# A change to a kernel

A Trainium2 kernel in raw Bass. Each change is traced through the code before it is run; then its result is given, and at the end why.

## The inputs

From the reference program:

~~~python
kernel_name = 'mk_flamingo_gated_d1_seqx_r8_8a1ce5'
~~~

The reference program's inputs, by name, type and shape:

~~~text
x: float32 [128, 64, 128]
ctx_1024: float32 [128, 64, 128]
g_xattn: float32 [1]
g_ffn: float32 [1]
L0_xattn_Wq: float32 [128, 128]
L0_xattn_Wk: float32 [128, 128]
L0_xattn_Wv: float32 [128, 128]
L0_xattn_Wp: float32 [128, 128]
L0_xattn_bp: float32 [128]
L0_ffn_gate_kernel: float32 [128, 8]
L0_ffn_w0_kernel: float32 [8, 128, 256]
L0_ffn_w1_kernel: float32 [8, 128, 256]
L0_ffn_wo_kernel: float32 [8, 256, 128]
~~~

## The kernel

This version passes the check below. Parts that the changes do not touch are left out, as marked.

~~~python
from contextlib import ExitStack
import concourse.bass as bass
from concourse import mybir
F32 = mybir.dt.float32
BF16 = mybir.dt.bfloat16
F32R = mybir.dt.float32r
U32 = mybir.dt.uint32
ALU = mybir.AluOpType
ACT = mybir.ActivationFunctionType
AX_X = mybir.AxisListType.X
P = 128
NB, S, D = 128, 64, 128
H, DH = 16, 8
NT = NB * S // P
PAIRS = H // 2
E, HID = 8, 256
ET = 2 * P
CAP = NT * P + ET
SPARE = E // 2
ZROWS = E * CAP + SPARE * ET
ROW = D + 2
EARLY = 3 * NT // 4
NFULL = 2 * EARLY * P // ET - (E - 1)
NET = (2 * NT + E - 1 + 1) // 2
NEARLY = (2 * EARLY + E - 1 + 1) // 2
PIECES = 2 * (NET - NFULL)
NTAB = NFULL + PIECES
SEG = 3 * E
NOWHERE = 2 * NT * P
EPS = 1e-5
SCALE = float(DH) ** -0.5
VW = 2 * (DH + 1)
VPAD = 64
VROW = (PAIRS - 1) * VW + VPAD
HALF = H // 2 * S
XW = D + E
class Tile:
    def __init__(self, unroll, turn, k):
        self.unroll, self.turn, self.k = unroll, turn, k
        self.val = k if turn is None else unroll * turn + k
    @property
    def lap(self):
        return self.k // self.unroll + (0 if self.turn is None else self.turn)
    def buf(self, n):
        return self.k % n
    def __add__(self, n):
        return Tile(self.unroll, self.turn, self.k + n)
class Pipeline:
    def __init__(self, tiles, behind, ahead, unroll, steady, turns):
        self.tiles, self.unroll, self.steady, self.turns = tiles, unroll, steady, turns
        self.first, self.last = -ahead, tiles - 1 + behind
    def at(self, step, off):
        turn, u = step
        if turn is None:
            return Tile(self.unroll, None, u + off) if 0 <= u + off < self.tiles else None
        return Tile(self.unroll, turn, self.steady + u + off)
    def run(self, eng, body, since=None, until=None):
        for t in range(self.first if since is None else since, self.steady):
            body((None, t))
        with eng.Fori(0, self.turns) as turn:
            for u in range(self.unroll):
                body((turn, u))
        for t in range(self.steady + self.unroll * self.turns, (self.last if until is None else until) + 1):
            body((None, t))
ATT_PE = Pipeline(NT, behind=2, ahead=5, unroll=8, steady=6, turns=5)
ATT_DVE = Pipeline(NT, behind=2, ahead=5, unroll=8, steady=7, turns=5)
ATT_ACT = Pipeline(NT, behind=6, ahead=1, unroll=8, steady=11, turns=5)
ATT_POOL = Pipeline(NT, behind=5, ahead=5, unroll=8, steady=10, turns=5)
EXPERTS = Pipeline(NET, behind=1, ahead=2, unroll=8, steady=18, turns=2)
SCATTERS = Pipeline(NET, behind=1, ahead=2, unroll=8, steady=26, turns=3)
CHUNK = 4
NCHUNK, CHUNKS_EARLY = NT // CHUNK, EARLY // CHUNK
COMBINE_AT = NET + 1 - CHUNKS_EARLY
def static(step, n):
    return step[0] is None and step[1] == n
def wait_for(eng, sem, t, back=0, per=1, part=None):
    v = per * (t.val - back) + (per if part is None else part + 1)
    if isinstance(v, int) and v <= 0:
        return
    eng.wait_ge(sem, v)
def wait_slot(eng, sems, t, per, back=0):
    n = len(sems)
    lap = t.k // n + (0 if t.turn is None else t.turn * (t.unroll // n))
    v = per * (lap + 1 - back // n)
    if isinstance(v, int) and v <= 0:
        return
    eng.wait_ge(sems[t.buf(n)], v)
def carry(eng):
    eng.nop(nofuse=True)
def flamingo_block(nc, A, out):
    with ExitStack() as ctx:
        def sb(name, shape, dt=F32):
            return ctx.enter_context(nc.sbuf_tensor(name, shape, dt))
        def ps(name, banks=1):
            return ctx.enter_context(nc.psum_tensor(name, [P, banks, 512] if banks > 1 else [P, 512], F32))
        def sem(name):
            return ctx.enter_context(nc.semaphore(name))
        xres = sb("xres", [P, NT, D])
        cring = sb("cring", [P, 4, D])
        xring = sb("xring", [P, 4, D])
        x1r = sb("x1r", [P, 4, XW])
        ident = sb("ident", [P, P])
        minus = sb("minus", [P, P], F32R)
        wnat = sb("wnat", [P, 4, D])
        wT = sb("wT", [P, 3, D])
        wTg = sb("wTg", [P, XW])
        idg = sb("idg", [P, XW])
        cosT = sb("cosT", [P, D])
        sinT = sb("sinT", [P, D])
        hmask = sb("hmask", [P, 4])
        gcol = sb("gcol", [P, 2])
        tg = sb("tg", [P, 2])
        bp = sb("bp", [P, D])
        bpc = sb("bpc", [P, 1])
        bpg = sb("bpg", [P, XW])
# ... lines 116 to 122 left out
        st1, st2 = sb("st1", [P, 2, 6]), sb("st2", [P, 2, 6])
# ... lines 124 to 140 left out
        zp = sb("zp", [P, 4, 2, ROW])
        top = sb("top", [P, 4, 8])
        idx = sb("idx", [P, 4, 8], U32)
# ... lines 144 to 151 left out
        before = sb("before", [P, 4, E], BF16)
# ... lines 153 to 161 left out
        psO = ps("psO")
# ... lines 163 to 166 left out
        minus_ready = sem("minus_ready")
        wT_ps, wT_sb, tanh_ready, bias_ready = sem("wT_ps"), sem("wT_sb"), sem("tanh_ready"), sem("bias_ready")
        logit_ps, logit_ready, bpc_in = sem("logit_ps"), sem("logit_ready"), sem("bpc_in")
        wp_in, turns_in, wp_ps = sem("wp_in"), sem("turns_in"), sem("wp_ps")
        st1_done, mv1_done, ve_done, rs_done, nm_done = sem("st1_done"), sem("mv1_done"), sem("ve_done"), sem("rs_done"), sem("nm_done")
        xc_ps, xc_sb = sem("xc_ps"), sem("xc_sb")
        q_ps, kv_ps, q_sb, rope_done = sem("q_ps"), sem("kv_ps"), sem("q_sb"), sem("rope_done")
        v9_done, kT_ps, k_sb = sem("v9_done"), sem("kT_ps"), sem("k_sb")
        s_ps, mx_done = [sem(f"s_ps{h}") for h in range(2)], [sem(f"mx_done{h}") for h in range(2)]
        shift_ps, exp_done = [sem(f"shift_ps{h}") for h in range(2)], [sem(f"exp_done{h}") for h in range(2)]
        p_ps, p_sb = [sem(f"p_ps{h}") for h in range(2)], [sem(f"p_sb{h}") for h in range(2)]
        pv_ps, rden_done, on_done = sem("pv_ps"), sem("rden_done"), sem("on_done")
        oT_ps, oT_sb, attn_ps, x1_done = sem("oT_ps"), sem("oT_sb"), sem("attn_ps"), sem("x1_done")
        st2_done, mv2_done, wq_step, gate_ps, gate_ready, wo_ready = sem("st2_done"), sem("mv2_done"), sem("wq_step"), sem("gate_ps"), sem("gate_ready"), sem("wo_ready")
        zn_done, lg_sb = sem("zn_done"), sem("lg_sb")
        kvr_done, top_done, idf_done = sem("kvr_done"), sem("top_done"), sem("idf_done")
        oh_done, gap_done, gaps_done, egap_done, chosen_done = sem("oh_done"), sem("gap_done"), sem("gaps_done"), sem("egap_done"), sem("chosen_done")
        before_done, place_ps = sem("before_done"), sem("place_ps")
        weight_done, place_done, hit_done, dest_done = sem("weight_done"), sem("place_done"), sem("hit_done"), sem("dest_done")
        tok_done, route_ready, pad_ready, spare_out = sem("tok_done"), sem("route_ready"), sem("pad_ready"), sem("spare_out")
        row_out = [sem(f"row_out{i}") for i in range(4)]
        x1_out = [sem(f"x1_out{i}") for i in range(2)]
        pad = sb("pad", [P, 2, ROW])
        cnt = sb("cnt", [P, E])
        ntu = sb("ntu", [P, 2, E], U32)
        early = sb("early", [P, 2, E], U32)
        ntf = sb("ntf", [P, E])
        ecnt = sb("ecnt", [P, E])
        ecu = sb("ecu", [P, 2, E], U32)
        ecf = sb("ecf", [P, E])
        seg_len = sb("seg_len", [P, SEG])
        seg_row = sb("seg_row", [P, SEG + 1])
        seg_step = sb("seg_step", [P, SEG])
        seg_end = sb("seg_end", [P, SEG])
# ... lines 201 to 233 left out
        def one(ap, t):
            return ap[:, t.val, :] if isinstance(t.val, int) else ap[:, bass.ds(t.val, 1), :].squeeze(1)
        def two(ap, t):
            return ap[:, t.val:t.val + 2, :] if isinstance(t.val, int) else ap[:, bass.ds(t.val, 2), :]
        def rows_in(eng, t):
            if t.turn is None and t.k == 0:
                eng.wait_ge(first_in, 32)
            else:
                wait_for(eng, tiles_in, t + (1 - t.buf(2)), per=16)
        def pad_list(eng, e):
            row = eng.value_load(padrow[0:1, e:e + 1], min_val=0, max_val=ZROWS - ET)
            eng.dma_start(lists[bass.ds(row, ET), :].rearrange("(p h) c -> p h c", h=2), pad[:, :, :]).then_inc(filled, 16)
        def late(t):
            return t.turn is None and t.k >= NFULL
        def entry(t, h):
            if late(t):
                k = NFULL + 2 * (t.k - NFULL) + h
                return slice(k, k + 1)
            return slice(t.val, t.val + 1) if isinstance(t.val, int) else bass.ds(t.val, 1)
        def rows_there(eng, t):
            if late(t):
                slot = range(t.buf(8), t.k + 1, 8)
                eng.wait_ge(z_in[t.buf(8)], sum(32 if n >= NFULL else 16 for n in slot))
            else:
                wait_slot(eng, z_in, t, 16)
        def expert(eng, t, h=0):
            return eng.value_load(table[0:1, 0, entry(t, h)], min_val=0, max_val=E - 1)
        yy = sb("yy", [P, 4, CHUNK, 2, D])
        y_in = [sem(f"y_in{i}") for i in range(4)]
        sum_done, total_done, out_done = sem("sum_done"), sem("total_done"), sem("out_done")
        EARLY_READY, LATE_READY = 11, 23
        r_d = results.rearrange("(c i p j) d -> p c i (j d)", j=2, i=CHUNK, p=P)
        xr_c = xres[:, :, :].rearrange("p (c i) d -> p c i d", i=CHUNK)
        o_c = o_d.rearrange("p (c i) d -> p c i d", i=CHUNK)
        with nc.Block() as block:
            @block.sync
            def _(sp):
                def scattered(t):
                    wait_for(sp, ve_done, t, back=-4)
                def load_ready(t):
                    wait_for(sp, tiles_in, t, back=1, per=16)
                    carry(sp)
                    wait_for(sp, xc_ps, t + 1, back=4)
                    wait_for(sp, st1_done, t + 1, back=4)
                def load(t):
                    carry(sp)
                    sp.dma_start(xring[:, t.buf(4):t.buf(4) + 2, :], two(x_d, t)).then_inc(tiles_in, 16)
                    sp.dma_start(cring[:, t.buf(4):t.buf(4) + 2, :], two(c_d, t)).then_inc(tiles_in, 16)
                def keep(t):
                    carry(sp)
                    sp.dma_start(two(xres, t), x1r[:, t.buf(4):t.buf(4) + 2, 0:D]).then_inc(x1_out[t.buf(4) // 2], 16)
                sp.dma_start(wnat[:, 0, :], A["L0_xattn_Wq"]).then_inc(wq_in, 16)
                sp.dma_start(xring[:, 0, :], x_d[:, 0, :]).then_inc(first_in, 16)
                sp.dma_start(cring[:, 0, :], c_d[:, 0, :]).then_inc(first_in, 16)
                sp.dma_start(cosT[:, :], A["rope_cos"]).then_inc(turns_in, 16)
                sp.dma_start(sinT[:, :], A["rope_sin"]).then_inc(turns_in, 16)
                sp.dma_start(xring[:, 1, :], x_d[:, 1, :]).then_inc(tiles_in, 16)
                sp.dma_start(cring[:, 1, :], c_d[:, 1, :]).then_inc(tiles_in, 16)
                sp.dma_start(hmask[:, :], A["head_mask"]).then_inc(tables_in, 16)
                sp.dma_start(gatew[:, :], A["L0_ffn_gate_kernel"]).then_inc(gate_in, 16)
                sp.dma_start(gcol[:, 0:1], A["g_xattn"].unsqueeze(0).broadcast_to([P, 1])).then_inc(gains_in, 16)
                sp.dma_start(gcol[:, 1:2], A["g_ffn"].unsqueeze(0).broadcast_to([P, 1])).then_inc(gains_in, 16)
                sp.dma_start(bp[:, :], A["L0_xattn_bp"].unsqueeze(0).broadcast_to([P, D])).then_inc(bpc_in, 16)
                sp.dma_start(bpc[:, :], A["L0_xattn_bp"].unsqueeze(1)).then_inc(bpc_in, 16)
                for t in range(2, 8, 2):
                    load_ready(Tile(4, None, t))
# ... lines 300 to 302 left out
                for e in range(E):
                    sp.dma_start(wo[:, e, :, :], A["L0_ffn_wo_kernel"][e].rearrange("(k h) d -> h k d", k=2)).then_inc(experts_in, 16)
                sp.wait_ge(e_const, 8)
                for n in range(SPARE):
                    sp.dma_start(lists[E * CAP + n * ET:E * CAP + (n + 1) * ET, :].rearrange("(p h) c -> p h c", h=2), pad[:, :, :]).then_inc(spare_out, 16)
                with sp.Fori(2, NT // 4) as turn:
                    for u in (0, 2):
                        wait_for(sp, x1_done, Tile(4, turn, u - 7))
                        carry(sp)
                        load_ready(Tile(4, turn, u))
                        scattered(Tile(4, turn, u - 7))
                        load(Tile(4, turn, u))
                        keep(Tile(4, turn, u - 8))
                def take(t):
                    rows = [sp.value_load(table[0:1, 1, entry(t, h)], min_val=0, max_val=ZROWS - (P if late(t) else ET))
                            for h in range(2 if late(t) else 1)]
                    wait_slot(sp, y_out, t, 32, back=8)
                    carry(sp)
                    if t.turn is not None or t.k >= 8:
                        wait_for(sp, y_sb, t, back=6)
                    carry(sp)
                    carry(sp)
                    if late(t):
                        for h in range(2):
                            sp.dma_start(zin[:, t.buf(8), h, :], lists[bass.ds(rows[h], P), :]).then_inc(z_in[t.buf(8)], 16)
                    else:
                        sp.dma_start(zin[:, t.buf(8), :, :], lists[bass.ds(rows[0], ET), :].rearrange("(p h) c -> p h c", h=2)).then_inc(z_in[t.buf(8)], 16)
                def fetch(k):
                    if k >= 4:
                        sp.wait_ge(total_done, k - 3)
                    sp.dma_start(yy[:, k % 4, :, :, :].rearrange("p i j d -> p i (j d)"), r_d[:, k, :, :]).then_inc(y_in[k % 4], 16)
                def results_out(tiles):
                    for i, n in enumerate(y_out):
                        sp.wait_ge(n, 32 * len(range(i, tiles, 8)))
                wait_for(sp, x1_done, Tile(4, None, NT - 7))
                scattered(Tile(4, None, NT - 7))
                keep(Tile(4, None, NT - 8))
                sp.wait_ge(early_table, EARLY_READY)
                for n in row_out:
                    sp.wait_ge(n, 32 * (EARLY // 4))
                for t in (0, 1):
                    take(Tile(8, None, t))
                for t in range(NT - 6, NT, 2):
                    for n in (t + 8 - NT, t + 9 - NT):
                        take(Tile(8, None, n))
                    wait_for(sp, x1_done, Tile(4, None, t + 1))
                    if t < NT - 2:
                        scattered(Tile(4, None, t + 1))
                    keep(Tile(4, None, t))
                for t in range(8, 16):
                    take(Tile(8, None, t))
                for e in range(E):
                    take(Tile(8, None, 16 + e))
                    if e == 0:
                        sp.wait_ge(late_table, 2)
                    pad_list(sp, e)
                with sp.Fori(3, NFULL // 8) as turn:
                    for u in range(8):
                        take(Tile(8, turn, u))
                for t in range(NFULL // 8 * 8, NFULL):
                    take(Tile(8, None, t))
# ... lines 364 to 379 left out
            def _(pe):
                def places(t, into):
                    wait_for(pe, chosen_done, t)
                    wait_for(pe, before_done, t, back=1)
                    wait_for(pe, place_done, t, back=4)
                    pe.matmul(into[:, 384:384 + 4 * E], lower[:, :], chosen[:, :, :], start=True, stop=False)
                    pe.matmul(into[:, 384:384 + 4 * E], allone[:, :], before[:, :, :], start=False, stop=True).then_inc(place_ps, 4)
                def count(into):
                    pe.matmul(into[:, 416:416 + E], allone[:, :], before[:, 0, :], start=True, stop=True).then_inc(count_ps, 1)
                def busy(n, into):
                    for _ in range(n):
                        pe.transpose(into, ident[:, :], ident[:, :])
                def inputs_turned(t):
                    rows_in(pe, t)
                    wait_for(pe, k_sb, t, back=3)
                    pe.transpose(psX[:, 0:P], xring[:, t.buf(4), :], ident[:, :])
                    pe.transpose(psX[:, P:2 * P], cring[:, t.buf(4), :], ident[:, :]).then_inc(xc_ps, 1)
                def keys_values(t):
                    wait_for(pe, xc_sb, t)
                    wait_for(pe, rope_done, t, back=1)
                    wait_for(pe, on_done, t, back=4)
                    pe.matmul(psK[:, 0:2 * D], xcT[:, t.buf(8), P:2 * P], wT[:, 1:3, :], start=True, stop=True).then_inc(kv_ps, 1)
                def queries(t):
                    wait_for(pe, xc_sb, t)
                    wait_for(pe, oT_sb, t, back=3)
                    pe.matmul(psO[:, 0:P], wT[:, 0, :], xcT[:, t.buf(8), 0:P], start=True, stop=True).then_inc(q_ps, 1)
                def attention_step(s):
                    def scores(t, h):
# ... lines 408 to 413 left out
                    def shift(h):
                        for g in (2 * h, 2 * h + 1):
                            last = pe.matmul(psH[h][:, g % 2, 0:256], minus[:, :],
                                             mx[:, 4 * g:4 * g + 4].unsqueeze(2).broadcast_to([P, 4, S]),
                                             start=False, stop=True, skip_group_check=True)
                        last.then_inc(shift_ps[h], 1)
                    def turn(t, h):
                        for n in range(4):
                            o = 256 + n % 2 * P
                            into = psG[:, n * P:(n + 1) * P] if h else psH[0][:, n // 2, o:o + P]
                            last = pe.transpose(into, ex[:, t.buf(2), h, n * P:(n + 1) * P], ident[:, :])
                        last.then_inc(p_ps[h], 1)
# ... lines 426 to 437 left out
                    if t := ATT_PE.at(s, 0):
                        if u := ATT_PE.at(s, 3):
                            wait_for(pe, q_sb, u)
                        wait_for(pe, oT_sb, t)
                        pe.matmul(psO[:, 368:368 + XW], xcT[:, t.buf(8), 0:P], idg[:, :], start=True, stop=False, skip_group_check=True)
                        pe.matmul(psO[:, 368:368 + XW], oT[:, t.buf(2), :], wTg[:, :], start=False, stop=True, skip_group_check=True).then_inc(attn_ps, 1)
                    if t := ATT_PE.at(s, 2):
                        wait_for(pe, mx_done[1], t)
# ... lines 446 to 453 left out
                    if static(s, -4):
# ... lines 455 to 457 left out
                        pe.matmul(psG[:, 2 * E:3 * E], wnat[:, 3, :], gatec[:, :], start=True, stop=True)
                        pe.matmul(psG[:, 3 * E:4 * E], bpc[:, 0:1].broadcast_to([P, P]), gatec[:, :], start=True, stop=True).then_inc(logit_ps, 1)
                        busy(2, psH[1][:, 1, 256:384])
                    if t := ATT_PE.at(s, 5):
# ... lines 462 to 510 left out
                def rows_turned(s):
                    if t := EXPERTS.at(s, 2):
                        rows_there(pe, t)
                        wait_for(pe, ez_sb, t, back=2)
                        for h in range(2):
                            last = pe.transpose(psZ[t.buf(2)][:, h * P:(h + 1) * P], zin[:, t.buf(8), h, 0:D], ident[:, :])
                        last.then_inc(ez_ps, 1)
# ... lines 518 to 592 left out
            @block.scalar
            def _(act):
                act.dma_start(wnat[:, 1, :], A["L0_xattn_Wk"]).then_inc(weights_in, 16)
                act.dma_start(wnat[:, 2, :], A["L0_xattn_Wv"]).then_inc(weights_in, 16)
                act.dma_start(wnat[:, 3, :], A["L0_xattn_Wp"]).then_inc(wp_in, 16)
                def half_gaps(t):
                    wait_for(act, gaps_done, t)
                    wait_for(act, weight_done, t, back=4)
                    nc.scalar.activation(egap[:, :], gaps[:, :], ACT.Tanh, scale=0.5).then_inc(egap_done, 4)
                def normalised(t):
                    wait_for(act, nm_done, t + (0 if t.buf(2) else 1))
                    wait_slot(act, row_out, t, 32, back=4)
                    nc.scalar.activation(zp[:, t.buf(4), :, 0:D], x1r[:, t.buf(4), 0:D].unsqueeze(1).broadcast_to([P, 2, D]), ACT.Identity,
                                         scale=rs[:, t.buf(4) // 2, 2 + t.buf(2):3 + t.buf(2)],
                                         bias=nmr[:, t.buf(4) // 2, t.buf(2):t.buf(2) + 1]).then_inc(zn_done, 1)
                def attention_step(s):
                    def exponentials(t, h):
                        nc.scalar.activation(ex[:, t.buf(2), h, :].rearrange("p (g c) -> p g c", g=2), psH[h][:, :, 0:256],
                                             ACT.Exp, scale=rs[:, t.buf(4) // 2, t.buf(2):t.buf(2) + 1]).then_inc(exp_done[h], 1)
                    def probabilities(t, h):
                        if h:
                            nc.scalar.copy(pT[:, t.buf(2), 1, :], psG[:, :]).then_inc(p_sb[1], 1)
                        else:
                            nc.scalar.copy(pT[:, t.buf(2), 0, :].rearrange("p (g c) -> p g c", g=2),
                                           psH[0][:, :, 256:512]).then_inc(p_sb[0], 1)
                    if t := ATT_ACT.at(s, 1):
                        wait_for(act, xc_ps, t)
                        wait_for(act, attn_ps, t, back=8)
                        nc.scalar.copy(xcT[:, t.buf(8), :], psX[:, 0:2 * P]).then_inc(xc_sb, 1)
                    if t := ATT_ACT.at(s, -2):
                        wait_for(act, shift_ps[0], t)
                        wait_for(act, p_ps[0], t, back=2)
                        wait_for(act, rs_done, t + (0 if t.buf(2) else 1))
                        exponentials(t, 0)
                    if t := ATT_ACT.at(s, -2):
                        wait_for(act, shift_ps[1], t)
                        wait_for(act, p_ps[1], t, back=2)
                        wait_for(act, rs_done, t + (0 if t.buf(2) else 1))
                        exponentials(t, 1)
                    if t := ATT_ACT.at(s, -3):
                        wait_for(act, oT_ps, t)
                        wait_for(act, attn_ps, t, back=2)
                        nc.scalar.copy(oT[:, t.buf(2), :], psO[:, P:2 * P]).then_inc(oT_sb, 1)
                    if (t := ATT_ACT.at(s, -6)) and t.buf(4) == 3:
                        half_gaps(t)
                    if t := ATT_ACT.at(s, -2):
                        wait_for(act, p_ps[0], t)
                        wait_for(act, pv_ps, t, back=2)
                        probabilities(t, 0)
                    if t := ATT_ACT.at(s, -2):
                        wait_for(act, p_ps[1], t)
                        wait_for(act, pv_ps, t, back=2)
                        probabilities(t, 1)
                    if t := ATT_ACT.at(s, 0):
                        wait_for(act, q_ps, t)
                        wait_for(act, s_ps[0], t, back=2)
                        nc.scalar.copy(qT[:, t.buf(2), :], psO[:, 0:P]).then_inc(q_sb, 1)
                    if t := ATT_ACT.at(s, -1):
                        wait_for(act, kvr_done, t)
                        wait_for(act, pv_ps, t, back=4)
                        for b in range(2):
                            for c in range(2):
                                src = kvr[b * S:(b + 1) * S, t.buf(2), D:2 * D] \
                                    .rearrange("p (n c w) -> p n c w", c=2, w=DH)[:, :, c, :]
                                dst = v9[c * S:(c + 1) * S, t.buf(4), b, 0:PAIRS * VW] \
                                    .rearrange("p (n c w) -> p n c w", c=2, w=DH + 1)[:, :, c, 0:DH]
                                last = nc.scalar.copy(dst, src)
                        last.then_inc(v9_done, 1)
                    if (t := ATT_ACT.at(s, -6)) and not (s[0] is None and s[1] >= NT + 2):
                        normalised(t)
                    if s[0] is None and EARLY + 3 <= s[1] < EARLY + 3 + E:
                        e = s[1] - (EARLY + 3)
                        if e == 0:
                            act.wait_ge(experts_in, 16 * (2 + E))
                        nc.scalar.activation(wo[:, e, :, :], wo[:, e, :, :], ACT.Copy, scale=tg[:, 1:2]).then_inc(wo_ready, 1)
                def weights(s):
                    if t := EXPERTS.at(s, 2):
                        e = [expert(act, t, h) for h in range(2 if late(t) else 1)]
                        wait_for(act, b_ps, t, back=2)
                        for h, n in enumerate(e):
                            last = nc.scalar.copy(wcur[:, t.buf(2), h, :, :], w01[:, bass.ds(n, 1), :, :].squeeze(1))
                        last.then_inc(w_done, 1)
                def silu(s):
                    if t := EXPERTS.at(s, 1):
                        wait_for(act, a_ps, t)
                        wait_for(act, h_done, t, back=2)
                        nc.scalar.activation(hs[:, t.buf(2), :], psA[t.buf(2)][:, :], ACT.Silu).then_inc(silu_done, 1)
# ... lines 680 to 687 left out
                def store(k):
                    act.wait_ge(total_done, k + 1)
                    act.dma_start(o_c[:, k, :, :], xr_c[:, k, :, :]).then_inc(out_done, 16)
                def experts_step(s):
                    if static(s, NFULL - 2):
# ... lines 693 to 729 left out
            def _(dve):
# ... lines 731 to 746 left out
                def gate():
                    dve.wait_ge(gate_ps, 1)
                    nc.vector.tensor_tensor(gatec[:, :], gatew[:, :], psG[:, 0:E], ALU.subtract).then_inc(gate_ready, 1)
                    nc.vector.tensor_copy(idg[:, 0:D], ident[:, :]).then_inc(logit_ready, 1)
                    dve.wait_ge(gate_ready, 1)
                    nc.vector.tensor_copy(idg[:, D:XW], gatec[:, :]).then_inc(logit_ready, 1)
# ... lines 753 to 789 left out
                def second_table(n):
                    if n == 0:
                        dve.wait_ge(count_ps, 2)
                        nc.vector.tensor_copy(cnt[:, :], psO[:, 416:416 + E]).then_inc(late_table, 1)
                        dve.wait_ge(late_table, 1)
                        nc.vector.tensor_tensor(padrow[:, :], cnt[:, :], base[:, :], ALU.add).then_inc(late_table, 1)
                        nc.vector.tensor_scalar(ntu[:, 0, :], cnt[:, :], float(P - 1), None, ALU.add).then_inc(late_table, 1)
                        nc.vector.tensor_scalar(ecu[:, 0, :], ecnt[:, :], float(P - 1), None, ALU.add).then_inc(late_table, 1)
                    if n == 1:
                        dve.wait_ge(late_table, 4)
# ... lines 800 to 805 left out
                    if n == 2:
# ... lines 807 to 809 left out
                        nc.vector.scalar_tensor_tensor(out=seg_row[:, E:2 * E], in0=seg_len[:, 0:E], scalar=float(P), in1=seg_row[:, 0:E],
                                                       op0=ALU.mult, op1=ALU.add).then_inc(late_table, 1)
                    if n == 3:
                        dve.wait_ge(late_table, 12)
                        nc.vector.scalar_tensor_tensor(out=seg_row[:, 2 * E:SEG], in0=seg_len[:, E:2 * E], scalar=float(P), in1=seg_row[:, E:2 * E],
                                                       op0=ALU.mult, op1=ALU.add).then_inc(late_table, 1)
                        nc.vector.tensor_tensor_scan(seg_end[:, :], seg_len[:, :], zeros[:, :], 0.0, ALU.add, ALU.add).then_inc(late_table, 1)
                        dve.wait_ge(late_table, 13)
                        nc.vector.tensor_tensor(seg_step[:, :], seg_row[:, 1:SEG + 1], seg_row[:, 0:SEG], ALU.subtract).then_inc(late_table, 1)
                        dve.wait_ge(late_table, 15)
                        nc.vector.scalar_tensor_tensor(out=jump[:, :], in0=seg_len[:, :], scalar=-float(P), in1=seg_step[:, :],
                                                       op0=ALU.mult, op1=ALU.add).then_inc(late_table, 1)
                    if n == 4:
                        dve.wait_ge(late_table, 16)
                        nc.vector.tensor_tensor(past[:, :, :], seg_end[:, :].unsqueeze(1).broadcast_to([P, PIECES, SEG]),
                                                tile_no[:, NFULL:NTAB].unsqueeze(2).broadcast_to([P, PIECES, SEG]), ALU.is_le).then_inc(late_table, 1)
                    if n == 5:
                        dve.wait_ge(late_table, 17)
# ... lines 828 to 831 left out
                    if n == 6:
                        dve.wait_ge(late_table, 19)
                        nc.vector.tensor_reduce(tfl[:, 0, NFULL:NTAB], hop[:, 0, :, :], AX_X, ALU.add).then_inc(late_table, 1)
                        nc.vector.tensor_reduce(tfl[:, 1, NFULL:NTAB], hop[:, 1, :, :], AX_X, ALU.add).then_inc(late_table, 1)
                    if n == 7:
                        dve.wait_ge(late_table, 21)
                        nc.vector.tensor_scalar(table[:, 0, NFULL:NTAB], tfl[:, 0, NFULL:NTAB], float(E - 1), None, ALU.min).then_inc(late_table, 1)
                        nc.vector.tensor_tensor(table[:, 1, NFULL:NTAB], tfl[:, 1, NFULL:NTAB], first_row[:, NFULL:NTAB], ALU.add).then_inc(late_table, 1)
                def rows(t, of):
                    wait_for(dve, place_ps, t)
                    nc.vector.tensor_tensor(place[:, :, :], of[:, 384:384 + 4 * E].rearrange("p (u e) -> p u e", u=4),
                                            base[:, :].unsqueeze(1).broadcast_to([P, 4, E]), ALU.add).then_inc(place_done, 4)
                def input_stats(t):
                    if t.turn is None and t.k == 1:
                        dve.wait_ge(first_in, 32)
                    rows_in(dve, t)
                    wait_for(dve, mv1_done, t, back=2)
                    for i in (1, 0):
                        carry(dve)
                        nc.vector.bn_stats(st1[:, 1 - i, :], xring[:, t.buf(4) - i, :]).then_inc(st1_done, 1)
                def means(t):
                    b = t.buf(4) // 2
                    wait_for(dve, rs_done, t, back=-4)
                    wait_for(dve, zn_done, t, back=4)
                    nc.vector.scalar_tensor_tensor(out=nmr[:, b, :], in0=mv[:, b, 2:4, 0], scalar=-1.0,
                                                   in1=rs[:, b, 2:4], op0=ALU.mult, op1=ALU.mult).then_inc(nm_done, 2)
                def hits(t):
                    wait_for(dve, place_done, t)
                    nc.vector.tensor_tensor(hit[:, :, :, :], oh[:, :, :, :],
                                            place[:, :, :].unsqueeze(2).broadcast_to([P, 4, 2, E]), ALU.mult).then_inc(hit_done, 4)
                def row_weights(t):
                    wait_for(dve, egap_done, t)
                    for i in (3, 2, 1, 0):
                        wait_slot(dve, row_out, t + -i, 32, back=4)
                    nc.vector.tensor_scalar(zp[:, :, 0, D + 1], egap[:, :], -0.5, 0.5, ALU.mult, ALU.add).then_inc(weight_done, 2)
                    nc.vector.tensor_scalar(zp[:, :, 1, D + 1], egap[:, :], 0.5, 0.5, ALU.mult, ALU.add).then_inc(weight_done, 2)
                def destinations(t):
                    wait_for(dve, hit_done, t)
                    with nc.allow_low_precision(reason="a row's number: whole and below 2**24"):
                        nc.vector.tensor_reduce(dest[:, :, :], hit[:, :, :, :], AX_X, ALU.add).then_inc(dest_done, 4)
                def attention_step(s):
                    def maxima(h):
                        nc.vector.tensor_reduce(mx[:, 8 * h:8 * h + 8].rearrange("p (g n) -> p g n", g=2),
                                                psH[h][:, :, 0:256].rearrange("p g (n k) -> p g n k", k=S),
                                                AX_X, ALU.max).then_inc(mx_done[h], 1)
                    if t := ATT_DVE.at(s, 1):
                        wait_for(dve, pv_ps, t)
                        wait_for(dve, oT_ps, t, back=2)
                        o = psK[:, 2 * D:2 * D + PAIRS * VW].rearrange("p (h w) -> p h w", w=DH + 1)
                        nc.vector.reciprocal(rden[:, :], o[:, :, DH]).then_inc(rden_done, 1)
                        wait_for(dve, rden_done, t)
                        nc.vector.tensor_tensor(on[:, t.buf(2), :].rearrange("p (h w) -> p h w", w=DH), o[:, :, 0:DH],
                                                rden[:, :].unsqueeze(2).broadcast_to([P, H, DH]), ALU.mult).then_inc(on_done, 1)
                    if (t := ATT_DVE.at(s, 4)) and t.buf(2):
                        wait_for(dve, st1_done, t)
                        wait_for(dve, rs_done, t, back=4)
                        for i in (1, 0):
                            carry(dve)
                            nc.vector.bn_aggr(mv[:, t.buf(4) // 2, 1 - i, :], st1[:, 1 - i, :]).then_inc(mv1_done, 1)
                    if (t := ATT_DVE.at(s, -1)) and t.buf(4) == 3:
                        wait_for(dve, idf_done, t)
                        nc.vector.tensor_tensor(oh[:, :, :, :], iot[:, :].unsqueeze(1).unsqueeze(1).broadcast_to([P, 4, 2, E]),
                                                idf[:, :, :].unsqueeze(3).broadcast_to([P, 4, 2, E]), ALU.is_equal).then_inc(oh_done, 4)
                    if t := ATT_DVE.at(s, 0):
                        wait_for(dve, attn_ps, t)
                        wait_for(dve, zn_done, t, back=4)
                        wait_slot(dve, [x1_out[i // 2] for i in range(4)], t, 16, back=4)
                        nc.vector.tensor_tensor(x1r[:, t.buf(4), :], psO[:, 368:368 + XW], bpg[:, :], ALU.add).then_inc(x1_done, 1)
                    if (t := ATT_DVE.at(s, 5)) and t.buf(2) and not static(s, -4):
                        input_stats(t)
                    if t := ATT_DVE.at(s, 3):
                        wait_for(dve, kT_ps, t)
                        wait_for(dve, s_ps[0], t, back=2)
                        nc.vector.tensor_tensor(kmask[:, t.buf(2), :, :], psX[:, 256:384].unsqueeze(1).broadcast_to([P, 4, D]),
                                                hmask[:, :].unsqueeze(2).broadcast_to([P, 4, D]), ALU.mult).then_inc(k_sb, 1)
                    if t := ATT_DVE.at(s, 0):
                        wait_for(dve, x1_done, t)
                        carry(dve)
                        nc.vector.bn_stats(st2[:, t.buf(2), :], x1r[:, t.buf(4), 0:D]).then_inc(st2_done, 1)
                        carry(dve)
                        nc.vector.max(top[:, t.buf(4), :], x1r[:, t.buf(4), D:XW]).then_inc(top_done, 1)
                    if t := ATT_DVE.at(s, 5):
                        wait_for(dve, kv_ps, t)
                        wait_for(dve, kvr_done, t, back=2)
                        swapped = psK[:, 0:2 * D].rearrange("p (a f o) -> p a f o", a=2, o=2)[:, :, :, ::-1]
                        sn = sinT[:, :].rearrange("p (f o) -> p f o", o=2).unsqueeze(1).broadcast_to([P, 2, D // 2, 2])
                        nc.vector.tensor_tensor(ropB[:, t.buf(2), :].rearrange("p (a f o) -> p a f o", a=2, o=2),
                                                swapped, sn, ALU.mult)
                    if t := ATT_DVE.at(s, 0):
                        wait_for(dve, st2_done, t)
                        carry(dve)
                        nc.vector.bn_aggr(mv[:, t.buf(4) // 2, 2 + t.buf(2), :], st2[:, t.buf(2), :]).then_inc(mv2_done, 1)
                    if (t := ATT_DVE.at(s, 0)) and t.buf(4) == 3:
                        wait_for(dve, top_done, t)
                        wait_for(dve, gaps_done, t, back=4)
                        nc.vector.tensor_tensor(gap[:, :], top[:, :, 1], top[:, :, 0], ALU.subtract).then_inc(gap_done, 4)
                    if (t := ATT_DVE.at(s, -2)) and t.buf(4) == 3:
                        rows(t, psX)
# ... lines 930 to 933 left out
                        cs = cosT[:, :].unsqueeze(1).broadcast_to([P, 2, D])
                        nc.vector.tensor_tensor(ropA[:, t.buf(2), :].rearrange("p (a f) -> p a f", a=2), kv, cs, ALU.mult).then_inc(rope_done, 1)
                    if (t := ATT_DVE.at(s, -2)) and t.buf(4) == 3:
                        hits(t)
                        row_weights(t)
                    if (t := ATT_DVE.at(s, -1)) and t.buf(2) and not static(s, NT):
                        means(t)
                    if (t := ATT_DVE.at(s, -2)) and t.buf(4) == 3:
                        destinations(t)
                    if t := ATT_DVE.at(s, 0):
                        wait_for(dve, top_done, t)
                        carry(dve)
                        nc.vector.max_index(idx[:, t.buf(4), :], top[:, t.buf(4), :], x1r[:, t.buf(4), D:XW]).then_inc(lg_sb, 1)
                    if (t := ATT_DVE.at(s, 0)) and t.buf(4) == 3:
                        wait_for(dve, lg_sb, t)
                        nc.vector.tensor_copy(idf[:, :, :], idx[:, :, 0:2]).then_inc(idf_done, 4)
                    if (t := ATT_DVE.at(s, -1)) and t.buf(4) == 3:
                        wait_for(dve, oh_done, t)
                        wait_for(dve, before_done, t, back=4)
                        nc.vector.tensor_tensor(chosen[:, :, :], oh[:, :, 0, :], oh[:, :, 1, :], ALU.add).then_inc(chosen_done, 4)
                    if t := ATT_DVE.at(s, 3):
                        wait_for(dve, s_ps[0], t)
                        wait_for(dve, shift_ps[0], t, back=1)
                        maxima(0)
                    if t := ATT_DVE.at(s, 3):
# ... lines 959 to 961 left out
                def inputs(s):
                    if t := EXPERTS.at(s, 2):
                        wait_for(dve, ez_ps, t)
                        wait_for(dve, b_ps, t, back=2)
                        nc.vector.tensor_copy(zT[:, t.buf(2), :], psZ[t.buf(2)][:, 0:ET]).then_inc(ez_sb, 1)
                def products(s):
                    if t := EXPERTS.at(s, 1):
                        wait_for(dve, b_ps, t)
                        wait_for(dve, silu_done, t)
                        wait_for(dve, y_ps, t, back=2)
                        nc.vector.tensor_tensor(hm[:, t.buf(2), :, :].rearrange("p k t -> p (k t)"), psB[t.buf(2)][:, :], hs[:, t.buf(2), :],
                                                ALU.mult).then_inc(h_done, 1)
                def combine(k):
                    dve.wait_ge(y_in[k % 4], 16 * (k // 4 + 1))
                    ya, yb = yy[:, k % 4, :, 0, :], yy[:, k % 4, :, 1, :]
                    nc.vector.tensor_tensor(ya, ya, yb, ALU.add).then_inc(sum_done, 1)
                    dve.wait_ge(sum_done, k + 1)
                    nc.vector.tensor_tensor(xr_c[:, k, :, :], xr_c[:, k, :, :], ya, ALU.add).then_inc(total_done, 1)
                def experts_step(s):
                    if s[0] is None:
                        second_table(s[1] - 7)
                    inputs(s)
                    products(s)
                    if s[0] is None and s[1] >= COMBINE_AT:
                        if s[1] == COMBINE_AT:
                            for n in x1_out:
                                dve.wait_ge(n, 16 * (NT // 4))
                        combine(s[1] - COMBINE_AT)
                input_stats(Tile(8, None, 1))
                gate()
                dve.wait_ge(turns_in, 16 * 2)
                attention_step((None, ATT_DVE.first))
                logits()
                attention_step((None, ATT_DVE.first + 1))
                dve.wait_ge(tables_in, 16)
                ATT_DVE.run(dve, attention_step, since=ATT_DVE.first + 2, until=NT - 3)
                inputs((None, -2))
                attention_step((None, NT - 2))
                inputs((None, -1))
# ... lines 1001 to 1017 left out
            def _(pool):
# ... lines 1019 to 1051 left out
                def scatter(t, rows):
# ... lines 1053 to 1055 left out
                    wait_for(pool, tok_done, end)
                    wait_for(pool, zn_done, t)
                    carry(pool)
                    for j in rows:
                        nc.gpsimd.indirect_dma_start(
                            lists, bass.IndirectOffsetOnAxis(ap=dest[:, t.buf(4), j:j + 1], axis=0),
                            zp[:, t.buf(4), j, :], None).then_inc(row_out[t.buf(4)], 16)
                def tokens(t):
                    src = tokid[:, t.val - 3:t.val + 1, :] if isinstance(t.val, int) else tokid[:, bass.ds(t.val - 3, 4), :]
                    for i in (3, 2, 1, 0):
                        wait_slot(pool, row_out, t + -i, 32, back=4)
                    carry(pool)
                    nc.gpsimd.tensor_copy(zp[:, :, :, D].bitcast(U32), src).then_inc(tok_done, 4)
                def counted(t):
                    wait_for(pool, place_ps, t)
                    wait_for(pool, before_done, t, back=1)
                    nc.gpsimd.tensor_tensor(before[:, 0, :], before[:, 3, :], chosen[:, 3, :], ALU.add).then_inc(before_done, 1)
                def powers(t, u):
                    if (t and t.buf(2)) or (u and not u.buf(2)):
# ... lines 1075 to 1079 left out
                        if t:
                            wait_for(pool, mv2_done, t)
                            wait_for(pool, zn_done, t, back=4)
                        nc.gpsimd.tensor_scalar(ve[:, b, r], mv[:, b, r, 1], EPS, None, ALU.add).then_inc(ve_done, 2)
                        wait_for(pool, ve_done, u + 1 if u else t, back=0 if u else -4)
                        nc.gpsimd.tensor_tensor(rs[:, b, r], ve[:, b, r], mhalf[:, r], ALU.pow).then_inc(rs_done, 2)
                def attention_step(s):
                    if t := ATT_POOL.at(s, 4):
                        wait_for(pool, rope_done, t)
                        wait_for(pool, kT_ps, t, back=2)
                        wait_for(pool, v9_done, t, back=2)
                        nc.gpsimd.tensor_tensor(kvr[:, t.buf(2), :], ropA[:, t.buf(2), :], ropB[:, t.buf(2), :],
                                                ALU.add).then_inc(kvr_done, 1)
                    if (t := ATT_POOL.at(s, -2)) and t.buf(4) == 3:
                        tokens(t)
                    if not static(s, NT - 1):
                        powers(ATT_POOL.at(s, 0), ATT_POOL.at(s, 3))
                    if (t := ATT_POOL.at(s, -2)) and t.buf(4) == 3:
                        counted(t)
                    if t := ATT_POOL.at(s, -5):
                        scatter(t, range(2))
                    if static(s, NT):
                        powers(ATT_POOL.at(s, -1), None)
                    if (t := ATT_POOL.at(s, -1)) and t.buf(4) == 3:
                        wait_for(pool, chosen_done, t)
                        for i in range(3):
                            wait_for(pool, before_done, t, back=4 - i)
                            nc.gpsimd.tensor_tensor(before[:, i + 1, :], before[:, i, :], chosen[:, i, :], ALU.add).then_inc(before_done, 1)
                    if (t := ATT_POOL.at(s, -1)) and t.buf(4) == 3:
                        wait_for(pool, gap_done, t)
                        wait_for(pool, egap_done, t, back=4)
                        wait_for(pool, rs_done, t, back=-4)
                        nc.gpsimd.tensor_tensor(gaps[:, :].rearrange("p (b i) -> p b i", b=2), gap[:, :].rearrange("p (b i) -> p b i", b=2),
                                                rs[:, :, 2:4], ALU.mult).then_inc(gaps_done, 4)
# ... lines 1114 to 1131 left out
_INS = ["x", "ctx_1024", "g_xattn", "g_ffn", "L0_xattn_Wq", "L0_xattn_Wk", "L0_xattn_Wv", "L0_xattn_Wp", "L0_xattn_bp",
        "L0_ffn_gate_kernel", "L0_ffn_w0_kernel", "L0_ffn_w1_kernel", "L0_ffn_wo_kernel"]
def shape_constants():
# ... lines 1135 to 1141 left out
    return {"rope_cos": np.tile(cos2, (P // S, 1)).astype(np.float32), "rope_sin": np.tile(sin2, (P // S, 1)).astype(np.float32),
            "head_mask": mask.astype(np.float32)}
def kernel(**inputs):
# ... lines 1145 to 1150 left out
    for name, a in [(n, inputs[n]) for n in _INS] + list(shape_constants().items()):
        a = _np.ascontiguousarray(a)
        arrays[f"in_{name}_dram"] = a
        args[name] = nc.dram_tensor(f"in_{name}_dram", a.shape, _mybir.dt.from_np(a.dtype), kind="ExternalInput").ap()
    args["lists"] = nc.dram_tensor("lists", (ZROWS, ROW), F32, kind="Internal").ap()
    args["results"] = nc.dram_tensor("results", (2 * NT * P, D), F32, kind="Internal").ap()
    out = nc.dram_tensor("out_0_dram", (NB, S, D), F32, kind="ExternalOutput").ap()
# ... lines 1158 to 1161 left out
~~~

## The check

Each version is built for the chip and then run in the instruction-level simulator with its race detector on. The run must end, and the outputs must be finite and agree with the reference within bounds. A version can fail by a data race, a semaphore race, a deadlock, NaN or inf, wrong values, a read of memory that it has not written, or a refusal by the build. The simulator fills memory that was never written with NaN and refuses most reads of bytes that still belong to an earlier tile.

## Change 1, to the kernel above

~~~diff
--- before.py
+++ after.py
@@ -95,10 +95,10 @@
             return ctx.enter_context(nc.psum_tensor(name, [P, banks, 512] if banks > 1 else [P, 512], F32))
         def sem(name):
             return ctx.enter_context(nc.semaphore(name))
-        xres = sb("xres", [P, NT, D])
+        x1 = sb("x1", [P, NT, D])
+        logit = sb("logit", [P, 4, XW - D])
         cring = sb("cring", [P, 4, D])
         xring = sb("xring", [P, 4, D])
-        x1r = sb("x1r", [P, 4, XW])
         ident = sb("ident", [P, P])
         minus = sb("minus", [P, P], F32R)
         wnat = sb("wnat", [P, 4, D])
@@ -176,7 +176,7 @@
         shift_ps, exp_done = [sem(f"shift_ps{h}") for h in range(2)], [sem(f"exp_done{h}") for h in range(2)]
         p_ps, p_sb = [sem(f"p_ps{h}") for h in range(2)], [sem(f"p_sb{h}") for h in range(2)]
         pv_ps, rden_done, on_done = sem("pv_ps"), sem("rden_done"), sem("on_done")
-        oT_ps, oT_sb, attn_ps, x1_done = sem("oT_ps"), sem("oT_sb"), sem("attn_ps"), sem("x1_done")
+        oT_ps, oT_sb, attn_ps, x1_done, logit_done = sem("oT_ps"), sem("oT_sb"), sem("attn_ps"), sem("x1_done"), sem("logit_done")
         st2_done, mv2_done, wq_step, gate_ps, gate_ready, wo_ready = sem("st2_done"), sem("mv2_done"), sem("wq_step"), sem("gate_ps"), sem("gate_ready"), sem("wo_ready")
         zn_done, lg_sb = sem("zn_done"), sem("lg_sb")
         kvr_done, top_done, idf_done = sem("kvr_done"), sem("top_done"), sem("idf_done")
@@ -185,7 +185,6 @@
         weight_done, place_done, hit_done, dest_done = sem("weight_done"), sem("place_done"), sem("hit_done"), sem("dest_done")
         tok_done, route_ready, pad_ready, spare_out = sem("tok_done"), sem("route_ready"), sem("pad_ready"), sem("spare_out")
         row_out = [sem(f"row_out{i}") for i in range(4)]
-        x1_out = [sem(f"x1_out{i}") for i in range(2)]
         pad = sb("pad", [P, 2, ROW])
         cnt = sb("cnt", [P, E])
         ntu = sb("ntu", [P, 2, E], U32)
@@ -263,7 +262,7 @@
         sum_done, total_done, out_done = sem("sum_done"), sem("total_done"), sem("out_done")
         EARLY_READY, LATE_READY = 11, 23
         r_d = results.rearrange("(c i p j) d -> p c i (j d)", j=2, i=CHUNK, p=P)
-        xr_c = xres[:, :, :].rearrange("p (c i) d -> p c i d", i=CHUNK)
+        xr_c = x1[:, :, :].rearrange("p (c i) d -> p c i d", i=CHUNK)
         o_c = o_d.rearrange("p (c i) d -> p c i d", i=CHUNK)
         with nc.Block() as block:
             @block.sync
@@ -279,9 +278,6 @@
                     carry(sp)
                     sp.dma_start(xring[:, t.buf(4):t.buf(4) + 2, :], two(x_d, t)).then_inc(tiles_in, 16)
                     sp.dma_start(cring[:, t.buf(4):t.buf(4) + 2, :], two(c_d, t)).then_inc(tiles_in, 16)
-                def keep(t):
-                    carry(sp)
-                    sp.dma_start(two(xres, t), x1r[:, t.buf(4):t.buf(4) + 2, 0:D]).then_inc(x1_out[t.buf(4) // 2], 16)
                 sp.dma_start(wnat[:, 0, :], A["L0_xattn_Wq"]).then_inc(wq_in, 16)
                 sp.dma_start(xring[:, 0, :], x_d[:, 0, :]).then_inc(first_in, 16)
                 sp.dma_start(cring[:, 0, :], c_d[:, 0, :]).then_inc(first_in, 16)
@@ -312,7 +308,6 @@
                         load_ready(Tile(4, turn, u))
                         scattered(Tile(4, turn, u - 7))
                         load(Tile(4, turn, u))
-                        keep(Tile(4, turn, u - 8))
                 def take(t):
                     rows = [sp.value_load(table[0:1, 1, entry(t, h)], min_val=0, max_val=ZROWS - (P if late(t) else ET))
                             for h in range(2 if late(t) else 1)]
@@ -336,7 +331,6 @@
                         sp.wait_ge(n, 32 * len(range(i, tiles, 8)))
                 wait_for(sp, x1_done, Tile(4, None, NT - 7))
                 scattered(Tile(4, None, NT - 7))
-                keep(Tile(4, None, NT - 8))
                 sp.wait_ge(early_table, EARLY_READY)
                 for n in row_out:
                     sp.wait_ge(n, 32 * (EARLY // 4))
@@ -348,7 +342,6 @@
                     wait_for(sp, x1_done, Tile(4, None, t + 1))
                     if t < NT - 2:
                         scattered(Tile(4, None, t + 1))
-                    keep(Tile(4, None, t))
                 for t in range(8, 16):
                     take(Tile(8, None, t))
                 for e in range(E):
@@ -602,7 +595,7 @@
                 def normalised(t):
                     wait_for(act, nm_done, t + (0 if t.buf(2) else 1))
                     wait_slot(act, row_out, t, 32, back=4)
-                    nc.scalar.activation(zp[:, t.buf(4), :, 0:D], x1r[:, t.buf(4), 0:D].unsqueeze(1).broadcast_to([P, 2, D]), ACT.Identity,
+                    nc.scalar.activation(zp[:, t.buf(4), :, 0:D], one(x1, t).unsqueeze(1).broadcast_to([P, 2, D]), ACT.Identity,
                                          scale=rs[:, t.buf(4) // 2, 2 + t.buf(2):3 + t.buf(2)],
                                          bias=nmr[:, t.buf(4) // 2, t.buf(2):t.buf(2) + 1]).then_inc(zn_done, 1)
                 def attention_step(s):
@@ -894,9 +887,8 @@
                                                 idf[:, :, :].unsqueeze(3).broadcast_to([P, 4, 2, E]), ALU.is_equal).then_inc(oh_done, 4)
                     if t := ATT_DVE.at(s, 0):
                         wait_for(dve, attn_ps, t)
-                        wait_for(dve, zn_done, t, back=4)
-                        wait_slot(dve, [x1_out[i // 2] for i in range(4)], t, 16, back=4)
-                        nc.vector.tensor_tensor(x1r[:, t.buf(4), :], psO[:, 368:368 + XW], bpg[:, :], ALU.add).then_inc(x1_done, 1)
+                        nc.vector.tensor_tensor(logit[:, t.buf(4), :], psO[:, 368 + D:368 + XW], bpg[:, D:XW], ALU.add).then_inc(logit_done, 1)
+                        nc.vector.tensor_tensor(one(x1, t), psO[:, 368:368 + D], bpg[:, 0:D], ALU.add).then_inc(x1_done, 1)
                     if (t := ATT_DVE.at(s, 5)) and t.buf(2) and not static(s, -4):
                         input_stats(t)
                     if t := ATT_DVE.at(s, 3):
@@ -905,11 +897,11 @@
                         nc.vector.tensor_tensor(kmask[:, t.buf(2), :, :], psX[:, 256:384].unsqueeze(1).broadcast_to([P, 4, D]),
                                                 hmask[:, :].unsqueeze(2).broadcast_to([P, 4, D]), ALU.mult).then_inc(k_sb, 1)
                     if t := ATT_DVE.at(s, 0):
-                        wait_for(dve, x1_done, t)
+                        wait_for(dve, logit_done, t)
                         carry(dve)
-                        nc.vector.bn_stats(st2[:, t.buf(2), :], x1r[:, t.buf(4), 0:D]).then_inc(st2_done, 1)
+                        nc.vector.bn_stats(st2[:, t.buf(2), :], one(x1, t)).then_inc(st2_done, 1)
                         carry(dve)
-                        nc.vector.max(top[:, t.buf(4), :], x1r[:, t.buf(4), D:XW]).then_inc(top_done, 1)
+                        nc.vector.max(top[:, t.buf(4), :], logit[:, t.buf(4), :]).then_inc(top_done, 1)
                     if t := ATT_DVE.at(s, 5):
                         wait_for(dve, kv_ps, t)
                         wait_for(dve, kvr_done, t, back=2)
@@ -943,7 +935,7 @@
                     if t := ATT_DVE.at(s, 0):
                         wait_for(dve, top_done, t)
                         carry(dve)
-                        nc.vector.max_index(idx[:, t.buf(4), :], top[:, t.buf(4), :], x1r[:, t.buf(4), D:XW]).then_inc(lg_sb, 1)
+                        nc.vector.max_index(idx[:, t.buf(4), :], top[:, t.buf(4), :], logit[:, t.buf(4), :]).then_inc(lg_sb, 1)
                     if (t := ATT_DVE.at(s, 0)) and t.buf(4) == 3:
                         wait_for(dve, lg_sb, t)
                         nc.vector.tensor_copy(idf[:, :, :], idx[:, :, 0:2]).then_inc(idf_done, 4)
@@ -984,8 +976,7 @@
                     products(s)
                     if s[0] is None and s[1] >= COMBINE_AT:
                         if s[1] == COMBINE_AT:
-                            for n in x1_out:
-                                dve.wait_ge(n, 16 * (NT // 4))
+                            dve.wait_ge(x1_done, NT)
                         combine(s[1] - COMBINE_AT)
                 input_stats(Tile(8, None, 1))
                 gate()
~~~

### Trace

1. Hunks in order.
- Allocation: `xres` becomes `x1` [P, 64, 128]. `x1r` [P, 4, 136] goes and `logit` [P, 4, 8] comes.
- Semaphores: `logit_done` is added and the `x1_out` pair is removed.
- `xr_c` is now a view of `x1`.
- SP: `keep` and its three call sites go.
- ACT `normalised`: the source is `one(x1, t)`.
- DVE sum: one add of 136 columns becomes two. The `logit` add (8 columns) increments `logit_done`, then the `x1` add (128 columns) increments `x1_done`. The waits on `zn_done` back=4 and on `x1_out` are dropped.
- DVE statistics: the wait is `logit_done` instead of `x1_done`. `bn_stats` reads `one(x1, t)` and `max` reads `logit`.
- `max_index` reads `logit`.
- DVE before `combine`: `dve.wait_ge(x1_done, NT)` replaces the loop over `x1_out`.

2. Space and names. `x1` has the size of `xres`, 64 × 128 × 4 = 32768 bytes per partition. `x1r` took 4 × 136 × 4 = 2176 bytes and `logit` takes 4 × 8 × 4 = 128, so the total falls. The printed lines use `xres` and `x1r` nowhere else after the edit. The widths are `XW - D` = 8, `psO[:, 496:504]` and `bpg[:, 128:136]`, all 8 columns. `psO[:, 368:496]` and `bpg[:, 0:128]` are both 128. Each add has one PSUM input and one SBUF input with an fp32 output in SBUF, which VectorE may do. Legality closes here.

3. Dynamic index. `one(x1, t)` gives `ap[:, t.val, :]` for an int and `bass.ds(t.val, 1)` with `squeeze(1)` otherwise. For ATT_DVE, steady=7, unroll 8, 5 turns: the first loop trip at offset 0 has val 7, and the last has 8*4+7+7 = 46. The static steps then run 47 to 63 at offset 0. In ACT `normalised` the offset is -6 with steady=11, so the loop starts at tile 5. All indices lie in 0..63, and each tile has its own slot in `x1`. No range problem.

4. The dropped `zn_done` and `x1_out` waits. They protected `x1r` slot `t % 4` from being overwritten while ACT or the copying DMA still read tile t-4. `x1` has 64 slots, each written once by this add, so tile t does not touch tile t-4. For `logit`, slot 0 at tile 4 is rewritten after `max_index` of tile 0 read it. At tile 3 DVE runs `wait_for(dve, lg_sb, t)`, value 4, before `idf`, so that read has completed before tile 4. The same holds for tiles 5, 6 and 7, whose slots' readers are covered by that value 4.

5. Did the dropped `zn_done` wait also guard `mv[:, b, 2:4]`? Pool reads it in `powers`, and DVE rewrites it four tiles later. `means` of an odd tile waits `rs_done` with back=-4, and `rs_done` follows `ve` on Pool by `wait_for(pool, ve_done, ...)`. For tile 5, `means` of tile 1 ran at step 2 and waited for that, so Pool's read of tiles 0 and 1 is past. The cross-engine part closes. The same-engine read by `means` is ordered only through other waits and is not needed for the verdict.

6. The new pair and its reader. The DVE stream at offset 0 is:
- `tensor_tensor(logit[...], ...).then_inc(logit_done, 1)`
- `tensor_tensor(one(x1, t), psO[:, 368:368 + D], ...).then_inc(x1_done, 1)`
- possibly `input_stats` at offset 5 and `kmask` at offset 3
- `wait_for(dve, logit_done, t)`, `carry(dve)`, `bn_stats(st2[...], one(x1, t))`.

Does `logit_done >= t+1` show that the `x1` add has landed? At tile 0 the wait value is 1. The `logit` add is issued first and gives that 1 on its own completion. The `x1` add is issued after it, so its write may be outstanding when the count reaches 1. The semaphore covers the earlier instruction only. `bn_stats` reads the bytes of the later one.

7. Could something between them order it? At step 0, `kmask` for tile 3 waits `kT_ps` and `s_ps[0]`, which PE raises for work on keys and scores. Neither printed wait names `x1_done` of this tile, though parts of the PE stream are left out. `input_stats` waits for `tiles_in` and `mv1_done` of earlier statistics. `carry` is a `nop`, which the sequencer handles alone, so it is no completion signal. An intervening op might hide the stale read on silicon, but it supplies no semaphore edge.

8. The last tiles decide it without any unseen line. At step 61, offset 3 would be tile 64 and offset 5 tile 66, so `ATT_DVE.at` returns None for both. The stream is then the `logit` add (62nd increment), the `x1` add of tile 61, the wait `logit_done >= 62`, the `nop` and `bn_stats` of `x1[:, 61, :]`. Steps 62 and 63 are the same with values 63 and 64. Nothing at all lies between writer and reader except the `nop` and a wait that the `logit` add satisfies. The Trainium skill, on the VectorE page about DRAIN, states that the pipeline flush does not make a same-engine read-after-write safe and that AWS's compiler treats one as needing a semaphore. The old code had that semaphore, `wait_for(dve, x1_done, t)` directly before `bn_stats`.

9. Other readers of the changed buffers. `max` reads `logit` after `logit_done`, which is right. `max_index` waits `top_done`, and `max` had itself waited on `logit_done`. ACT `normalised` waits `nm_done`, which follows `bn_aggr`, `st2_done` and `bn_stats`. `bn_stats` was issued after the `x1` add on DVE's in-order queue, so that chain reaches past the add. `combine` waits `x1_done >= 64`, a total of 64 increments over 64 tiles, so it can be met. It writes chunks in place only after `y_in`, whose results come from rows scattered after `zn_done`.

10. Semaphores and deadlock. `logit_done` has a single incrementer, DVE, in order, so waits on it are unambiguous. SP's remaining waits on `x1_done` still get one increment per tile. `x1_out` has no printed waiter left. No hang follows.

11. Weighing. The one fault is the read of `x1` by `bn_stats`, ordered behind `logit_done` instead of the add that writes those bytes. It is missing an edge on every schedule, most plainly at tiles 61 to 63. Stale statistics or NaN from unwritten `x1` could be a consequence, but the race detector should report the unordered write and read first. The forecast is a data race.

Verdict before the run: it fails with a data race (chance of passing: 4 in 100).

### Result

The version failed with a data race.

~~~text
RaceCondition: Single-core race (core 0)
READ(x1) without proper synchronization with prior op WRITE(x1) which is DVE instruction #48, but this READ is only synchronized with DVE instructions through #47.
Prior Instruction I-10545 : DVE TensorTensor out=[dt.float32@x1_set:[[8192, 128], [1, 128]]] in=[dt.float32@psO_set+368:[[512, 128], [1, 128]], dt.float32@bpg_set:[[136, 128], [1, 128]]] op=AluOpType.add  update:S[x1_done]++1
Current Instruction I-10557 : DVE BNStats out=[dt.float32@st2_set:[[12, 128], [1, 6]]] in=[dt.float32@x1_set:[[8192, 128], [1, 128]]]  update:S[st2_done]++1
~~~

## Trying a fix

Steps 6 and 8 found this: `bn_stats` (I-10557) reads `x1` synchronised only through DVE #47, which `logit_done` covers, while the `x1` add (I-10545) is #48 and increments `x1_done`. The wait must name `x1_done`; swapping the adds would leave `x1_done` covering only the first `psO` read.

~~~diff
--- before.py
+++ after.py
@@ -898,5 +898,5 @@
                                                 hmask[:, :].unsqueeze(2).broadcast_to([P, 4, D]), ALU.mult).then_inc(k_sb, 1)
                     if t := ATT_DVE.at(s, 0):
-                        wait_for(dve, logit_done, t)
+                        wait_for(dve, x1_done, t)
                         carry(dve)
                         nc.vector.bn_stats(st2[:, t.buf(2), :], one(x1, t)).then_inc(st2_done, 1)
~~~

The wait now counts the later add, #48, and the VectorE queue order brings the earlier `logit` add under it, so `bn_stats` and `max` are both covered. `x1_done` rises once per tile, so t+1 can be met before the read. `logit_done` keeps no printed waiter, which is harmless. The remaining risk is a hidden second fault from the dropped `zn_done` and `x1_out` waits; the chain through `means`, `silu_done` and `y_in` appears to replace them, so a pass is likely. Chance of passing: 91 in 100.

The patched version passed the check.

The pass confirms that waiting on `x1_done` closes the race and that no second fault showed in the check; the patched version was not run on a chip. It cures the fault. `max` now also waits for the `x1` addition that it does not read, and `logit_done` has no printed waiter left, so its increment could go. The stand-ins that the forecast names for the dropped waits were not tested alone. "The wait must name `x1_done`" is too strong for the reported race: with the two adds swapped, the `logit_done` wait would cover both of them. The objection to the swap is about reuse of `psO`, and it rests on left-out lines, since no printed PE line waits on `x1_done`.

## Why change 1 failed

The deciding rule comes from the Trainium skill's VectorE page: the DRAIN does not make a same-engine read-after-write safe. In the passing kernel one addition wrote all 136 columns, and the single `x1_done` wait after it covered both `bn_stats` and `max`.

A chip could be harmed (not run). That page reports a stale tail when a tile is read directly after its write, and one intervening VectorE operation removes the effect. At steps 61 to 63 the printed code puts none between the pair, so those tiles are exposed.

The trace in hindsight. The forecast was right. Step 6 decided it, and step 8 freed it from the left-out PE lines that step 7 notes.

Recounted and holding: 2176 and 128 bytes, columns 496 to 504, loop tiles 7 to 46, wait values 62 to 64, and no offset-3 or offset-5 tile at step 61.

The patched version also drops the `zn_done` and `x1_out` waits, so the simulator accepts what steps 4 and 5 examined, including the same-engine read that step 5 left open.

To carry over. When one VectorE instruction is split into two with separate semaphores, check for each later reader that its wait, a chain of waits or an explicit drain covers the half that writes its bytes, for example by that half's own semaphore or by that of a later compute instruction (not a `nop`) on the same in-order queue, since a wait met by the earlier half does not cover the later one.
